# Reordering the projection stage's per-group schedule across TensorE, ScalarE and VectorE

A Trainium2 kernel in raw Bass, reviewed for correctness before it was run.

## The reference

~~~python
import numpy as np
import jax
import jax.numpy as jnp
def _softmax(x, axis=-1):
    return jax.nn.softmax(x, axis=axis)
def _gelu(x):
    return jax.nn.gelu(x, approximate=True)
def _silu(x):
    return jax.nn.silu(x)
def _sigmoid(x):
    return jax.nn.sigmoid(x)
def _layernorm(x, axis=-1, eps=1e-05):
    m = jnp.mean(x, axis=axis, keepdims=True)
    v = jnp.var(x, axis=axis, keepdims=True)
    return (x - m) / jnp.sqrt(v + eps)
def _scatter_add(tgt, idx, src, axis=0):
    return tgt.at[idx].add(src)
def _segment_sum(src, seg, n):
    return jax.ops.segment_sum(src, seg, n)
kernel_name = 'mk_seq_preln_d1_jaxref_r4_96f8ed'
def setup_inputs(seed: int=0):
    np.random.seed(seed)
    _w = jnp.asarray
    def _L0_attn_setup():
        import jax, jax.numpy as jnp
        import numpy as np
        B, T, D = (2, 512, 256)
        H = 16
        HD = D // H
        WINDOW = 128
        N_GLOBAL = 1
        SCALE = 1.0 / np.sqrt(HD)
        def _attend_mask(T):
            idx = jnp.arange(T)
            dist = jnp.abs(idx[:, None] - idx[None, :])
            attend = dist <= WINDOW
            glb = idx < N_GLOBAL
            attend = attend | glb[:, None] | glb[None, :]
            return attend
        key = jax.random.key(seed)
        ks = jax.random.split(key, 5)
        scale_w = 1.0 / np.sqrt(D)
        return {'x': jax.random.normal(ks[0], (B, T, D), dtype=jnp.float32), 'Wq': jax.random.normal(ks[1], (D, D), dtype=jnp.float32) * scale_w, 'Wk': jax.random.normal(ks[2], (D, D), dtype=jnp.float32) * scale_w, 'Wv': jax.random.normal(ks[3], (D, D), dtype=jnp.float32) * scale_w, 'Wo': jax.random.normal(ks[4], (D, D), dtype=jnp.float32) * scale_w}
    _L0_attn_in = _L0_attn_setup()
    def _L0_ffn_setup():
        import jax, jax.numpy as jnp
        import numpy as np
        def _bitlinear(x, w_latent):
            scale = jax.lax.stop_gradient(jnp.clip(jnp.mean(jnp.abs(w_latent), axis=1, keepdims=True), 1e-05, None))
            tern = jnp.clip(jnp.round(w_latent / scale), -1.0, 1.0)
            w = w_latent + jax.lax.stop_gradient(tern - w_latent)
            return x @ (w * scale).T
        key = jax.random.key(seed)
        ks = jax.random.split(key, 6)
        dim, hidden, rank = (256, 1024, 16)
        B, S = (4, 1024)
        x = jax.random.normal(ks[0], (B, S, dim), dtype=jnp.float32)
        w_fc = 0.02 * jax.random.normal(ks[1], (hidden, dim), dtype=jnp.float32)
        w_proj = 0.02 * jax.random.normal(ks[2], (dim, hidden), dtype=jnp.float32)
        u = 0.02 * jax.random.normal(ks[3], (hidden, rank), dtype=jnp.float32)
        v = 0.02 * jax.random.normal(ks[4], (rank, dim), dtype=jnp.float32)
        fast_b = jax.random.normal(ks[5], (rank, rank), dtype=jnp.float32)
        gate = jnp.float32(0.05)
        return {'x': x, 'fast_b': fast_b, 'w_fc': w_fc, 'w_proj': w_proj, 'u': u, 'v': v, 'gate': gate}
    _L0_ffn_in = _L0_ffn_setup()
    _d = {'L0_attn_x': _L0_attn_in['x'], 'L0_attn_Wq': _L0_attn_in['Wq'], 'L0_attn_Wk': _L0_attn_in['Wk'], 'L0_attn_Wv': _L0_attn_in['Wv'], 'L0_attn_Wo': _L0_attn_in['Wo'], 'L0_ffn_fast_b': _L0_ffn_in['fast_b'], 'L0_ffn_w_fc': _L0_ffn_in['w_fc'], 'L0_ffn_w_proj': _L0_ffn_in['w_proj'], 'L0_ffn_u': _L0_ffn_in['u'], 'L0_ffn_v': _L0_ffn_in['v'], 'L0_ffn_gate': _L0_ffn_in['gate']}
    _x0 = _d['L0_attn_x']
    _d['L0_attn_x'] = jax.random.normal(jax.random.fold_in(jax.random.key(seed), 1), (4, 2048, 256), dtype=_x0.dtype)
    del _x0
    return _d
def reference(L0_attn_x, L0_attn_Wq, L0_attn_Wk, L0_attn_Wv, L0_attn_Wo, L0_ffn_fast_b, L0_ffn_w_fc, L0_ffn_w_proj, L0_ffn_u, L0_ffn_v, L0_ffn_gate):
    def _L0_attn_ref(x, Wq, Wk, Wv, Wo):
        import jax, jax.numpy as jnp
        import numpy as np
        B, T, D = (2, 512, 256)
        H = 16
        HD = D // H
        WINDOW = 128
        N_GLOBAL = 1
        SCALE = 1.0 / np.sqrt(HD)
        def _attend_mask(T):
            idx = jnp.arange(T)
            dist = jnp.abs(idx[:, None] - idx[None, :])
            attend = dist <= WINDOW
            glb = idx < N_GLOBAL
            attend = attend | glb[:, None] | glb[None, :]
            return attend
        Bb, Tt, Dd = x.shape
        q = (x @ Wq.T).reshape(Bb, Tt, H, HD).transpose(0, 2, 1, 3)
        k = (x @ Wk.T).reshape(Bb, Tt, H, HD).transpose(0, 2, 1, 3)
        v = (x @ Wv.T).reshape(Bb, Tt, H, HD).transpose(0, 2, 1, 3)
        attend = _attend_mask(Tt)
        logits = jnp.einsum('bhqd,bhkd->bhqk', q, k) * SCALE
        logits = jnp.where(attend[None, None, :, :], logits, -jnp.inf)
        weights = jax.nn.softmax(logits, axis=-1)
        weights = jnp.nan_to_num(weights)
        out = jnp.einsum('bhqk,bhkd->bhqd', weights, v)
        out = out.transpose(0, 2, 1, 3).reshape(Bb, Tt, Dd)
        return out @ Wo.T
    def _L0_ffn_ref(x, fast_b, w_fc, w_proj, u, v, gate):
        import jax, jax.numpy as jnp
        import numpy as np
        def _bitlinear(x, w_latent):
            scale = jax.lax.stop_gradient(jnp.clip(jnp.mean(jnp.abs(w_latent), axis=1, keepdims=True), 1e-05, None))
            tern = jnp.clip(jnp.round(w_latent / scale), -1.0, 1.0)
            w = w_latent + jax.lax.stop_gradient(tern - w_latent)
            return x @ (w * scale).T
        h = _bitlinear(x, w_fc) + gate * (x @ v.T @ fast_b.T @ u.T)
        r = jnp.maximum(h, 0.0)
        return _bitlinear(r * r, w_proj)
    x = L0_attn_x
    x = x + _L0_attn_ref(_layernorm(x, axis=-1), L0_attn_Wq, L0_attn_Wk, L0_attn_Wv, L0_attn_Wo)
    x = x + _L0_ffn_ref(_layernorm(x, axis=-1), L0_ffn_fast_b, L0_ffn_w_fc, L0_ffn_w_proj, L0_ffn_u, L0_ffn_v, L0_ffn_gate)
    return x
_drawn_inputs = setup_inputs
def setup_inputs(seed=0):
    import zlib
    import numpy as np
    out = dict(_drawn_inputs(seed))
    spreads = {}
    factors = {'L0_ffn_fast_b': 8.0, 'L0_ffn_u': 8.0, 'L0_ffn_v': 8.0}
    for name, (base, spread) in spreads.items():
        noise = np.random.default_rng([zlib.crc32(name.encode()), seed]).standard_normal(out[name].shape)
        drawn = base * np.exp(spread * noise) if base else spread * noise
        out[name] = jnp.asarray(drawn.astype(out[name].dtype))
    for name, factor in factors.items():
        out[name] = (out[name] * factor).astype(out[name].dtype)
    return out
~~~

## The kernel before

This version passed the check below.

Parts that the change does not touch are left out, as marked.

~~~python
from contextlib import ExitStack
import numpy as np
import concourse.bass as bass
from concourse import mybir
ACT = mybir.ActivationFunctionType
ALU = mybir.AluOpType
AX = mybir.AxisListType
F32 = mybir.dt.float32
F32R = mybir.dt.float32r
BF16 = mybir.dt.bfloat16
P = 128
B, T, D = 4, 2048, 256
H, HD = 16, 16
HID = 1024
RANK = 16
N = B * T
KT = D // P
GT = 512
TB = GT // P
G = N // GT
GB = T // GT
VW = HD + 1
VROW = H * VW
EPS = 1e-5
QSCALE = 1.0 / float(np.sqrt(HD))
NEG = -3.0e38
ROUND = 4
DMA = 16
HIGH, MID, LOW = 0, 1, 2
K_SLOTS = (HIGH, MID, LOW, HIGH, MID, HIGH)
Q_SLOTS = (HIGH, HIGH, HIGH, MID, MID, LOW)
SLOT_ROWS = len(K_SLOTS) * HD
SHIFT_ROWS = 3
NQ = 4
UPG = H // NQ
UNITS = G * UPG
UPB = GB * UPG
WIN = GT + 2 * P
class Group:
    def __init__(self, i, k):
        self.g = i * ROUND + k
        self.par, self.half = k % 2, i * (ROUND // 2) + k // 2
        self.ring, self.turn = k % 4, i * (ROUND // 4) + k // 4
def wait(eng, sem, value):
    if isinstance(value, int) and value <= 0:
        return
    eng.wait_ge(sem, value)
class Turn:
# ... lines 49 to 53 left out
    def wait(self, value):
        self.looped = self.looped or not isinstance(value, int)
        if self.looped and isinstance(value, int):
            self.eng.wait_ge(self.sem, value)
        else:
            self.eng.wait_ge(self.sem, self.value)
            self.eng.reg_add(self.value, self.value, self.step)
def sweep(eng, body, lags):
    def fixed(it):
        return lambda lag: Group(0, it - lag) if 0 <= it - lag < G else None
    first = -(-lags // ROUND)
    for it in range(first * ROUND):
# ... lines 66 to 76 left out
class Norm:
    STEPS = 9
    def __init__(self, nc, ctx, name):
        def sb(n, shape):
            return ctx.enter_context(nc.sbuf_tensor(f"{name}_{n}", shape, F32))
# ... lines 82 to 89 left out
        self.s_step = ctx.enter_context(nc.semaphore(f"{name}_step"))
        self.s_sd = ctx.enter_context(nc.semaphore(f"{name}_sd"))
        self.s_back = ctx.enter_context(nc.semaphore(f"{name}_back"))
    def begin(self, v):
        self.stats_turn = Turn(v, self.s_step, f"{self.name}_stats_turn", 1, 3)
    def front(self, v, x, q):
        par, base = q.par, q.g * 3
        for t in range(TB):
# ... lines 98 to 105 left out
    def root(self, a, q):
        a.wait_ge(self.s_step, q.g * 3 + 3)
        a.activation(self.sd[:, q.par, :], self.ve[:, q.par, :], ACT.Sqrt).then_inc(self.s_sd, 1)
    def back(self, v, x, xn, q):
        par, base = q.par, q.g * 6
        v.wait_ge(self.s_sd, q.g + 1)
        v.reciprocal(self.r0[:], self.sd[:, par, :]).then_inc(self.s_back, 1)
        v.wait_ge(self.s_back, base + 1)
        v.tensor_tensor(self.t0[:], self.ve[:, par, :], self.r0[:], ALU.mult).then_inc(self.s_back, 1)
        v.wait_ge(self.s_back, base + 2)
        v.tensor_tensor(self.t0[:], self.t0[:], self.r0[:], ALU.mult).then_inc(self.s_back, 1)
        v.wait_ge(self.s_back, base + 3)
        v.tensor_scalar(self.t0[:], self.t0[:], -0.5, 1.5, ALU.mult, ALU.add).then_inc(self.s_back, 1)
        v.wait_ge(self.s_back, base + 4)
        v.tensor_tensor(self.rs[:], self.t0[:], self.r0[:], ALU.mult).then_inc(self.s_back, 1)
        v.wait_ge(self.s_back, base + 5)
        for t in range(TB):
            ins = v.tensor_scalar(xn[:, t, :], x[:, t, :], self.mv[:, par, t, 0:1], self.rs[:, t:t + 1],
                                  ALU.subtract, ALU.mult)
        ins.then_inc(self.s_back, 1)
    def done(self, q):
        return q.g * 6 + 6
def three_pass(pe, out, lhs_hi, lhs_lo, rhs_hi, rhs_lo):
# ... lines 129 to 134 left out
def stage_project(nc, x, weights, qk_dram, kf_dram, va_dram):
    with ExitStack() as ctx:
        def sb(name, shape, dt=F32):
            return ctx.enter_context(nc.sbuf_tensor(f"p_{name}", shape, dt))
        def sem(name):
            return ctx.enter_context(nc.semaphore(f"p_{name}"))
        ident = sb("ident", [P, P])
        w_in = sb("w_in", [P, 3, KT, D])
        wt_hi = sb("wt_hi", [P, 3, KT, D], F32R)
        wt_lo = sb("wt_lo", [P, 3, KT, D], F32R)
        xb = sb("x", [P, 4, TB, D])
        xn = sb("xn", [P, 2, TB, D])
        xt_hi = sb("xt_hi", [P, 2, KT, GT], F32R)
        xt_lo = sb("xt_lo", [P, 2, KT, GT], F32R)
        parts = sb("parts", [P, 2, 2 * KT, 3, GT], BF16)
        rest = sb("rest", [P, 2 * KT, GT])
        kf = sb("kf", [P, 2, KT, GT])
        va = sb("va", [P, 2, TB, H, VW])
        banks = [ctx.enter_context(nc.psum_tensor(f"p_bank{i}", [P, GT], F32)) for i in range(8)]
        t_bank, qk_bank, v_bank = banks[0:2], banks[2:6], banks[6:8]
        norm = Norm(nc, ctx, "n1")
        s_w, s_id, s_ones = sem("weights_in"), sem("ident"), sem("ones")
        s_wt, s_whi, s_wlo = sem("w_turned"), sem("w_hi"), sem("w_lo")
        s_x = [sem(f"x_in{i}") for i in range(4)]
        s_t, s_hi, s_lo = sem("turned"), sem("xt_hi"), sem("xt_lo")
        s_qk, s_v = sem("qk"), sem("v")
        s_kf, s_high, s_rest, s_mid, s_low, s_vout = (
            sem("kf"), sem("high"), sem("rest"), sem("mid"), sem("low"), sem("v_out"))
        s_out = [sem("out0"), sem("out1")]
        STORES = 8
        x_v = x.rearrange("b (g t p) d -> (b g) p t d", t=TB, p=P)
        LN, LT, LP = 1, 2, 3
        block = ctx.enter_context(nc.Block())
        @block.sync
        def _(sp):
            for w in range(3):
                sp.dma_start(w_in[:, w], weights[w].rearrange("(m p) k -> p m k", p=P)).then_inc(s_w, DMA)
            def body(at):
                if q := at(0):
                    wait(sp, norm.s_back, (q.g - 4) * 6 + 6)
                    sp.dma_start(xb[:, q.ring], x_v[bass.ds(q.g, 1)].rearrange("a p t d -> (a p) t d")
                                 ).then_inc(s_x[q.ring], DMA)
                if q := at(LP):
                    sp.wait_ge(s_kf, q.g * 2 + 2)
                    sp.wait_ge(s_low, q.g * 4 + 4)
                    cols = bass.ds(q.g * GT, GT)
                    for s in range(2):
                        for part in range(3):
                            sp.dma_start(qk_dram[s, part, :, cols].rearrange("(m p) t -> p m t", p=P),
                                         parts[:, q.par, KT * s:KT * s + KT, part, :]).then_inc(s_out[q.par], DMA)
                    sp.dma_start(kf_dram[:, cols].rearrange("(m p) t -> p m t", p=P),
                                 kf[:, q.par]).then_inc(s_out[q.par], DMA)
                    sp.wait_ge(s_vout, q.g * 2 + 2)
                    sp.dma_start(va_dram[cols, :].rearrange("(t p) n -> p t n", p=P),
                                 va[:, q.par].rearrange("p t h e -> p t (h e)")).then_inc(s_out[q.par], DMA)
            sweep(sp, body, LP)
            for par in range(2):
                sp.wait_ge(s_out[par], DMA * STORES * (G // 2))
        @block.gpsimd
        def _(pool):
            pool.memset(va[:, :, :, :, HD:VW], 1.0).then_inc(s_ones, 1)
            identity(pool, ident[:], s_id)
            def body(at):
                if q := at(LP):
                    for u in range(2 * KT):
                        pool.wait_ge(s_mid, q.g * 4 + u + 1)
                        pool.tensor_tensor(parts[:, q.par, u, LOW, :], rest[:, u, :],
                                           parts[:, q.par, u, MID, :], ALU.subtract).then_inc(s_low, 1)
            sweep(pool, body, LP)
        @block.tensor
        def _(pe):
            pe.wait_ge(s_id, 2)
            for w in range(3):
                pe.wait_ge(s_w, 3 * DMA)
                for k in range(KT):
                    for m in range(KT):
                        ins = pe.transpose(banks[w][:, k * D + m * P:k * D + m * P + P],
                                           w_in[:, w, m, k * P:k * P + P], ident[:])
                ins.then_inc(s_wt, 1)
            pe.wait_ge(s_wlo, 3)
            def body(at):
                if q := at(LT):
                    pe.wait_ge(norm.s_back, norm.done(q))
                    for k in range(KT):
                        wait(pe, s_lo, (q.g - 1) * KT + k + 1)
                        for t in range(TB):
                            ins = pe.transpose(t_bank[k][:, t * P:t * P + P],
                                               xn[:, q.par, t, k * P:k * P + P], ident[:])
                        ins.then_inc(s_t, 1)
                if q := at(LP):
                    pe.wait_ge(s_lo, q.g * KT + KT)
                    xh = [xt_hi[:, q.par, k, :] for k in range(KT)]
                    xl = [xt_lo[:, q.par, k, :] for k in range(KT)]
                    for u in range(2 * KT):
                        w, m = u // KT, (u % KT) * P
                        wait(pe, s_rest, (q.g - 1) * 4 + u + 1)
                        three_pass(pe, qk_bank[u][:], [wt_hi[:, w, k, m:m + P] for k in range(KT)],
                                   [wt_lo[:, w, k, m:m + P] for k in range(KT)], xh, xl).then_inc(s_qk, 1)
                    for c in range(2):
                        wait(pe, s_vout, (q.g - 1) * 2 + c + 1)
                        for t in range(2):
                            cut = slice((2 * c + t) * P, (2 * c + t + 1) * P)
                            ins = three_pass(pe, v_bank[c][:, t * D:t * D + D], [a[:, cut] for a in xh],
                                             [a[:, cut] for a in xl], [wt_hi[:, 2, k, :] for k in range(KT)],
                                             [wt_lo[:, 2, k, :] for k in range(KT)])
                        ins.then_inc(s_v, 1)
            sweep(pe, body, LP)
        @block.scalar
        def _(act):
            for w in range(3):
                act.wait_ge(s_wt, w + 1)
                act.activation(wt_hi[:, w].rearrange("p k n -> p (k n)"), banks[w][:], ACT.Copy).then_inc(s_whi, 1)
            def mid(q, u):
                act.wait_ge(s_rest, q.g * 4 + u + 1)
                act.activation(parts[:, q.par, u, MID, :], rest[:, u, :], ACT.Copy).then_inc(s_mid, 1)
            def body(at):
                if q := at(LN):
                    norm.root(act, q)
                if q := at(LT):
                    wait(act, s_v, (q.g - 2) * 2 + 2)
                    for k in range(KT):
                        act.wait_ge(s_t, q.g * KT + k + 1)
                        act.activation(xt_hi[:, q.par, k, :], t_bank[k][:], ACT.Copy).then_inc(s_hi, 1)
                if q := at(LP):
                    wait(act, s_out[q.par], q.half * DMA * STORES)
                    for u in range(2 * KT):
                        act.wait_ge(s_qk, q.g * 4 + u + 1)
                        if u >= KT:
                            act.activation(kf[:, q.par, u - KT, :], qk_bank[u][:], ACT.Copy).then_inc(s_kf, 1)
                        act.activation(parts[:, q.par, u, HIGH, :], qk_bank[u][:], ACT.Copy,
                                       scale=QSCALE if u < KT else 1.0).then_inc(s_high, 1)
                        if u:
                            mid(q, u - 1)
                    mid(q, 2 * KT - 1)
                    if isinstance(q.g, int) and q.g == 0:
                        act.wait_ge(s_ones, 1)
                    for c in range(2):
                        act.wait_ge(s_v, q.g * 2 + c + 1)
                        for t in range(2):
                            ins = act.activation(va[:, q.par, 2 * c + t, :, 0:HD],
                                                 v_bank[c][:, t * D:t * D + D].rearrange("p (h e) -> p h e", h=H),
                                                 ACT.Copy)
                        ins.then_inc(s_vout, 1)
            sweep(act, body, LP)
        @block.vector
        def _(dve):
            norm.begin(dve)
            for w in range(3):
                dve.wait_ge(s_whi, w + 1)
                dve.tensor_tensor(wt_lo[:, w].rearrange("p k n -> p (k n)"), banks[w][:],
                                  wt_hi[:, w].bitcast(F32).rearrange("p k n -> p (k n)"),
                                  ALU.subtract).then_inc(s_wlo, 1)
            def body(at):
                if q := at(LN):
                    dve.wait_ge(s_x[q.ring], (q.turn + 1) * DMA)
                    norm.front(dve, xb[:, q.ring], q)
                if q := at(LT):
                    for k in range(KT):
                        dve.wait_ge(s_hi, q.g * KT + k + 1)
                        dve.tensor_tensor(xt_lo[:, q.par, k, :], t_bank[k][:], xt_hi[:, q.par, k, :].bitcast(F32),
                                          ALU.subtract).then_inc(s_lo, 1)
                if q := at(LP):
                    for u in range(2 * KT):
                        dve.wait_ge(s_high, q.g * 4 + u + 1)
                        wait(dve, s_low, (q.g - 1) * 4 + u + 1)
                        dve.scalar_tensor_tensor(out=rest[:, u, :], in0=qk_bank[u][:],
                                                 scalar=QSCALE if u < KT else 1.0,
                                                 in1=parts[:, q.par, u, HIGH, :],
                                                 op0=ALU.mult, op1=ALU.subtract).then_inc(s_rest, 1)
                if q := at(LN):
                    wait(dve, s_t, (q.g - 2) * KT + KT)
                    norm.back(dve, xb[:, q.ring], xn[:, q.par], q)
            sweep(dve, body, LP)
class Unit:
    def __init__(self, b, i):
        self.i, self.gi, self.hq = i, i // UPG, i % UPG
        self.n = b * UPB + i
        self.g = b * GB + self.gi
        self.batch = b
        self.gpar = self.gi % 2
        self.ghalf = b * (GB // 2) + self.gi // 2
        self.upar = i % 2
        self.uhalf = b * (UPB // 2) + i // 2
def march(eng, body, lags):
    def step(b, i):
        def at(lag):
            j = i - lag
            if j >= 0:
                return Unit(b, j) if not isinstance(b, int) or b < B else None
            if isinstance(b, int) and b == 0:
                return None
            return Unit(b - 1, j + UPB)
        return at
    for i in range(UPB):
        body(step(0, i))
    with eng.Fori(1, B) as b:
        for i in range(UPB):
            body(step(b, i))
    for i in range(lags):
        body(step(B, i))
SCORE_TILES = ((0, 0, 1, 0, 3), (0, 3, -1, 0, 1),
               (1, 0, 0, 0, 2), (1, 2, 3, 2, 2),
               (2, 0, 4, 3, 1), (2, 1, 2, 1, 3))
HEAD_COLS = 3 * GT
CUT_LOW = ((0, 1), (6, 1), (8, 2))
CUT_HIGH = ((2, 2), (5, 1), (11, 1))
SUM_ORDER = (1, 2, 0, 3, -1, 4)
CHUNK = 2 * GT
CHUNKS = NQ * HEAD_COLS // CHUNK
TILES = NQ * TB
TURN_OF_TILE = tuple(j + 1 if j < 2 else j + 2 for j in range(TILES))
TURN_OF_M, TURN_OF_S = 0, 3
L_KEY0, L_MAX, L_SHIFT, L_SCORE, L_SUM, L_OUT = 2, 3, 4, 5, 6, 7
def in_group(gi, kb):
    return not (gi == 0 and kb == -1) and not (gi == GB - 1 and kb == TB)
def stage_attend(nc, qk_dram, va_dram, o_dram):
    with ExitStack() as ctx:
        def sb(name, shape, dt=F32):
            return ctx.enter_context(nc.sbuf_tensor(f"a_{name}", shape, dt))
        def sem(name):
            return ctx.enter_context(nc.semaphore(f"a_{name}"))
# ... lines 356 to 360 left out
        k0 = sb("k0", [P, H], BF16)
        ident = sb("ident", [P, P])
        band = sb("band", [P, 3 * P + 1], BF16)
        gate0 = sb("gate0", [P, NQ, TB])
# ... lines 365 to 377 left out
        score = [ctx.enter_context(nc.psum_tensor(f"a_score{i}", [P, CHUNK], F32)) for i in range(2)]
        sum_bank = [ctx.enter_context(nc.psum_tensor(f"a_sum{i}", [P, GT], F32)) for i in range(2)]
        turn = [ctx.enter_context(nc.psum_tensor(f"a_turn{i}", [P, GT], F32)) for i in range(2)]
        s_init, s_pool = sem("init"), sem("pool_init")
        s_load = [[sem(f"qk_in{g}{q}") for q in range(UPG)] for g in range(2)]
        s_v, s_v0 = [sem("v_in0"), sem("v_in1")], sem("v0_in")
        s_row = [sem("row0"), sem("row1")]
        s_k0 = sem("k0")
# ... lines 386 to 395 left out
        LOADS = 2 * len(K_SLOTS)
        block = ctx.enter_context(nc.Block())
        def window(gi):
            return (1 if gi == 0 else 0), (TB + 1 if gi == GB - 1 else TB + 2)
        @block.sync
        def _(sp):
            def body(at):
                if u := at(0):
# ... lines 404 to 408 left out
                    for s in range(len(K_SLOTS)):
# ... lines 410 to 413 left out
                        sp.dma_start(qw[u.gpar][u.hq][r, :, :],
                                     qk_dram[0, Q_SLOTS[s], h0 * HD:(h0 + NQ) * HD, queries]
                                     .rearrange("(h d) t -> d h t", d=HD)).then_inc(s_load[u.gpar][u.hq], DMA)
                if (u := at(L_MAX)) and u.hq == 0:
                    wait(sp, s_sum, (u.n - UPG * 2) + UPG)
                    lo, hi = window(u.gi)
                    sp.dma_start(vw[:, u.gpar, lo:hi, :],
                                 va_dram[bass.ds(u.g * GT + (lo - 1) * P, (hi - lo) * P), :]
                                 .rearrange("(w p) n -> p w n", p=P)).then_inc(s_v[u.gpar], DMA)
                if (u := at(L_SCORE)) and u.i == 0:
                    wait(sp, s_t0, u.n)
                    sp.dma_start(v0[:], va_dram[bass.ds(u.batch * T, 1), :].to_broadcast((P, VROW))
                                 ).then_inc(s_v0, DMA)
                if u := at(L_SHIFT):
                    sp.wait_ge(s_shift, u.n * 4 + 4)
                    for part in range(SHIFT_ROWS):
                        row = qw[u.gpar][u.hq][SLOT_ROWS + part:SLOT_ROWS + part + 1, :, :]
                        sp.dma_start(row.rearrange("s h (t q) -> s (h t) q", q=P),
                                     shift[:, u.upar, part, :]).then_inc(s_row[u.upar], DMA)
                if (u := at(L_OUT)) and u.hq == UPG - 1:
                    sp.wait_ge(s_o, u.n + 1)
                    sp.dma_start(o_dram[bass.ds(u.g * GT, GT), :].rearrange("(t p) d -> p t d", p=P),
# ... lines 436 to 440 left out
        def _(pool):
            identity(pool, ident[:], s_pool)
            pool.memset(band[:], 0.0).then_inc(s_pool, 1)
            pool.wait_ge(s_pool, 3)
# ... lines 445 to 484 left out
        def _(pe):
            pe.wait_ge(s_init, 5)
            pe.wait_ge(s_pool, 2)
            def body(at):
                um, ux, us, up, uo = at(L_SHIFT), at(L_MAX), at(L_SCORE), at(L_SUM), at(L_OUT)
                def bank_read(turn_no):
# ... lines 491 to 493 left out
                    elif turn_no == TURN_OF_M + 2:
                        if um:
                            pe.wait_ge(s_m_read, um.n + 1)
                    elif turn_no == TURN_OF_S + 2 and uo:
                        pe.wait_ge(s_s_read, uo.n + 1)
                    elif ux:
                        tile = max(j for j in range(TILES) if TURN_OF_TILE[j] in (turn_no - 2, turn_no - 4))
                        pe.wait_ge(s_tile_read, ux.n * TILES + tile + 1)
                    elif um:
                        pe.wait_ge(s_tile_read, UNITS * TILES)
                    else:
                        pe.wait_ge(s_s_read, uo.n)
                def maxima_turned():
                    if um:
                        pe.wait_ge(s_d0, um.n + 1)
                        bank_read(TURN_OF_M)
                        pe.transpose(turn[TURN_OF_M % 2][:, 0:P], mx[:, um.hq, :], ident[:]).then_inc(s_m, 1)
                def sums_turned():
                    if uo:
                        pe.wait_ge(s_sumout, uo.n + 1)
                        bank_read(TURN_OF_S)
                        for t in range(TB):
                            ins = pe.transpose(turn[TURN_OF_S % 2][:, t * P:t * P + P],
                                               sums[:, uo.upar, t * P:t * P + P], ident[:])
                        ins.then_inc(s_s, 1)
                def max_tile(j):
# ... lines 520 to 527 left out
                    bank_read(k)
                    lo = P if ux.gi == 0 and t == 0 else 0
                    hi = 2 * P if ux.gi == GB - 1 and t == TB - 1 else 3 * P
                    q, kk = qw[ux.gpar][ux.hq], kw[ux.gpar][ux.hq]
                    lhs = q[0:SLOT_ROWS, h, t * P:t * P + P]
                    pe.matmul(turn[k % 2][:, lo:hi], lhs, kk[0:SLOT_ROWS, h, t * P + lo:t * P + hi],
                              start=True, stop=True)
                    key = ux.hq * NQ + h
                    pe.matmul(turn[k % 2][:, hi:hi + 1], lhs, k0[0:SLOT_ROWS, key:key + 1],
                              start=True, stop=True).then_inc(s_tile, 1)
                def score_bank(n):
# ... lines 539 to 546 left out
                    q, kk = qw[us.gpar][us.hq], kw[us.gpar][us.hq]
                    tiles = [x for x in SCORE_TILES if x[0] == third and in_group(us.gi, x[2])]
                    for _, col, kb, qb, m in tiles:
                        ins = pe.matmul(
# ... lines 551 to 555 left out
                def sum_block(o):
# ... lines 557 to 559 left out
                    if o == 0:
                        pe.wait_ge(s_cut, up.n + 1)
                        wait(pe, s_sumout, up.n - 1)
                        if up.hq == 0:
                            pe.wait_ge(s_v[up.gpar], (up.ghalf + 1) * DMA)
                    last = [x for x in SUM_ORDER if in_group(up.gi, x)][-1]
                    if in_group(up.gi, kb):
# ... lines 567 to 593 left out
        def _(act):
            def body(at):
                if u := at(L_OUT):
                    act.wait_ge(s_sum, u.n + 1)
                    wait(act, s_s, u.n - 1)
                    act.activation(sums[:, u.upar, :], sum_bank[u.upar][:], ACT.Copy).then_inc(s_sumout, 1)
                us, ud = at(L_SCORE), at(L_SHIFT)
                for c in range(CHUNKS):
                    if us:
# ... lines 603 to 605 left out
                        act.activation(pe_w[:, us.upar, c * CHUNK:(c + 1) * CHUNK], score[c % 2][:], ACT.Exp
                                       ).then_inc(s_exp, 1)
                    if ud and c == 0:
                        act.wait_ge(s_d0, ud.n + 1)
                        wait(act, s_num, ud.n - 3)
# ... lines 611 to 614 left out
        def _(dve):
# ... lines 616 to 626 left out
            def body(at):
# ... lines 628 to 633 left out
                if um:
# ... lines 635 to 640 left out
                    dve.scalar_tensor_tensor(out=neg[:, 0, :], in0=t_in, scalar=-1.0, in1=high,
                                             op0=ALU.mult, op1=ALU.subtract).then_inc(s_m_read, 1)
                    dve.wait_ge(s_m_read, um.n + 1)
                    dve.tensor_copy(mid, neg[:, 0, :]).then_inc(s_shift, 1)
                    dve.wait_ge(s_shift, um.n * 4 + 2)
                    dve.tensor_tensor(neg[:, 1, :], neg[:, 0, :], mid, ALU.subtract).then_inc(s_shift, 1)
                    dve.wait_ge(s_shift, um.n * 4 + 3)
                    dve.tensor_copy(low, neg[:, 1, :]).then_inc(s_shift, 1)
# ... lines 649 to 687 left out
def stage_row_zero(nc, qk_dram, kf_dram, va_dram, o_dram):
    CH = T // GT
    NB = T // P
    QR = 32
    RUN = 32
    with ExitStack() as ctx:
        def sb(name, shape, dt=F32):
            return ctx.enter_context(nc.sbuf_tensor(f"z_{name}", shape, dt))
        def sem(name):
            return ctx.enter_context(nc.semaphore(f"z_{name}"))
# ... lines 698 to 714 left out
        scores = ctx.enter_context(nc.psum_tensor("z_scores", [P, T], F32))
        turned = ctx.enter_context(nc.psum_tensor("z_turned", [P, 2, GT], F32))
        sums = ctx.enter_context(nc.psum_tensor("z_sums", [P, GT], F32))
        total = ctx.enter_context(nc.psum_tensor("z_total", [P, GT], F32))
# ... lines 719 to 724 left out
        def _(sp):
# ... lines 726 to 732 left out
            for b in range(B):
                sp.dma_start(va[:, b], va_dram[b * T:(b + 1) * T, :].rearrange("(n p) e -> p n e", p=P)
                             ).then_inc(s_v, DMA)
            sp.wait_ge(s_row, 1)
            sp.dma_start(o_dram[0:N:T, :], row[:].rearrange("b h e -> b (h e)")).then_inc(s_out, DMA)
            sp.wait_ge(s_out, DMA)
        @block.gpsimd
        def _(pool):
# ... lines 741 to 746 left out
            for b in range(B):
                pool.affine_select(out=own[:], in_=own[:], compare_op=ALU.not_equal, fill=1.0, base=-QR * b,
                                   pattern=[[-1, H], [0, VW]], channel_multiplier=1).then_inc(s_pool, 1)
                pool.wait_ge(s_pool, count[1] + 2 + b)
            pool.memset(ident[:], 1.0).then_inc(s_pool, 1)
            pool.wait_ge(s_pool, count[1] + 6)
            pool.affine_select(out=ident[:], in_=ident[:], compare_op=ALU.is_equal, fill=0.0, base=0,
                               pattern=[[-1, P]], channel_multiplier=1).then_inc(s_pool, 1)
            assert count[1] + 7 == 3 * (KT + 1) + 7
        POOL_DONE = 3 * (KT + 1) + 7
        @block.vector
        def _(dve):
            dve.memset(qd[:], 0.0).then_inc(s_qd, 1)
            dve.wait_ge(s_q, 3 * KT * DMA)
            dve.wait_ge(s_pool, POOL_DONE)
            dve.tensor_tensor(q0[:], qp[:, HIGH], qp[:, MID], ALU.add).then_inc(s_qd, 1)
            dve.wait_ge(s_qd, 2)
            dve.tensor_tensor(q0[:], q0[:], qp[:, LOW], ALU.add).then_inc(s_qd, 1)
# ... lines 765 to 790 left out
        def _(pe):
# ... lines 792 to 800 left out
            for n in range(NB // TB):
# ... lines 802 to 805 left out
                ins.then_inc(s_turn, 1)
            pe.wait_ge(s_v, B * DMA)
            pe.wait_ge(s_wt, NB // TB)
            for n in range(NB):
# ... lines 810 to 816 left out
def stage_feed(nc, x, o_dram, wo, fast_b, w_fc, w_proj, u, v, gate, out):
    MH = HID // P
    with ExitStack() as ctx:
        def sb(name, shape, dt=F32):
            return ctx.enter_context(nc.sbuf_tensor(f"f_{name}", shape, dt))
        def sem(name):
            return ctx.enter_context(nc.semaphore(f"f_{name}"))
# ... lines 824 to 849 left out
        banks = [ctx.enter_context(nc.psum_tensor(f"f_bank{i}", [P, GT], F32)) for i in range(8)]
# ... lines 851 to 864 left out
        WEIGHTS = 7
        block = ctx.enter_context(nc.Block())
        LA, LX, LF, LB = 1, 2, 3, 4
        @block.sync
        def _(sp):
# ... lines 870 to 879 left out
            def body(at):
                if q := at(LB):
                    sp.wait_ge(s_fin, q.g * KT + KT)
                    sp.dma_start(out_v[bass.ds(q.g, 1)].rearrange("a p t d -> (a p) t d"), xb[:, q.ring]
                                 ).then_inc(s_out[q.ring], DMA)
                if q := at(0):
                    wait(sp, s_ot, (q.g - 2) * KT + KT)
                    sp.dma_start(ob[:, q.par], o_dram[bass.ds(q.g * GT, GT), :]
                                 .rearrange("(t p) d -> p t d", p=P)).then_inc(s_o[q.par], DMA)
                    wait(sp, s_out[q.ring], q.turn * DMA)
                    sp.dma_start(xb[:, q.ring], x_v[bass.ds(q.g, 1)].rearrange("a p t d -> (a p) t d")
                                 ).then_inc(s_x[q.ring], DMA)
            sweep(sp, body, LB)
            for i in range(4):
# ... lines 894 to 907 left out
        def _(pe):
# ... lines 909 to 914 left out
            ins.then_inc(s_pt, 1)
            pe.transpose(banks[1][:, 0:P], u_in[:].rearrange("p m r -> p (m r)"), ident[:]).then_inc(s_pt, 1)
            pe.wait_ge(s_prep, 1)
            pe.matmul(banks[2][:, 0:D], fb_rep[:].rearrange("a m b -> a (m b)"), v_in[:],
# ... lines 919 to 944 left out
            def body(at):
                qa, qx, qf, qb = at(LA), at(LX), at(LF), at(LB)
                def back():
                    if not qb:
                        return
                    pe.wait_ge(s_yc, qb.g * KT + KT)
                    for c in range(2):
                        if qf:
                            pe.wait_ge(s_lo, qf.g * KT + c + 1)
                        wait(pe, s_fin, qb.g * KT)
                        for t in range(2):
                            for m in range(KT):
                                ins = pe.transpose(t_bank[c][:, t * D + m * P:t * D + m * P + P],
                                                   yt[:, m, (2 * c + t) * P:(2 * c + t + 1) * P], ident[:])
                        ins.then_inc(s_back, 1)
                def turn_o():
                    if not qa:
                        return
                    pe.wait_ge(s_o[qa.par], (qa.half + 1) * DMA)
                    for k in range(KT):
                        if qb:
                            pe.wait_ge(s_fin, qb.g * KT + k + 1)
                        else:
                            wait(pe, s_lo, (qa.g - 2) * KT + k + 1)
                            wait(pe, s_otc, (qa.g - 1) * KT + k + 1)
                        for t in range(TB):
# ... lines 971 to 973 left out
                def turn_norm():
                    if not qx:
                        return
                    pe.wait_ge(norm.s_back, norm.done(qx))
                    for k in range(KT):
                        if qa:
# ... lines 980 to 997 left out
                def hidden(j):
                    if not qf:
                        return
                    if j == 0:
                        pe.wait_ge(s_lo, qf.g * KT + KT)
                    wait(pe, s_r, qf.g * MH + j - 1)
                    three_pass(pe, h_bank[j % 2][:], [w1_hi[:, k, j * P:j * P + P] for k in range(KT)],
                               [w1_lo[:, k, j * P:j * P + P] for k in range(KT)],
                               [xt_hi[:, qf.par, k, :] for k in range(KT)],
                               [xt_lo[:, qf.par, k, :] for k in range(KT)]).then_inc(s_h, 1)
                def output(j):
                    if not qf:
# ... lines 1010 to 1031 left out
        def _(act):
            act.wait_ge(s_pt, 1)
            act.activation(wo_t[:].rearrange("p k n -> p (k n)"), banks[0][:], ACT.Copy).then_inc(s_pc, 1)
            act.wait_ge(s_pt, 2)
            act.activation(u_t[:], banks[1][:, 0:P], ACT.Copy).then_inc(s_pc, 1)
            act.wait_ge(s_pc, 2)
            for m in range(MH):
                act.activation(u_m[:, m, :], u_t[:], ACT.Copy, scale=tile_of[:, m:m + 1]).then_inc(s_pc, 1)
            for n in range(4):
                act.wait_ge(s_pt, 2 + n + 1)
                k, c = n // 2, n % 2 * GT
                act.activation(w1_hi[:, k, c:c + GT], banks[n % 2][:], ACT.Copy).then_inc(s_w1hi, 1)
            for n in range(4):
                act.wait_ge(s_pt, 6 + n + 1)
# ... lines 1046 to 1052 left out
            def body(at):
                qa, qx, qf, qb = at(LA), at(LX), at(LF), at(LB)
                for j in range(MH):
# ... lines 1056 to 1059 left out
                    if j == 1 and qa:
                        for k in range(KT):
                            act.wait_ge(s_ot, qa.g * KT + k + 1)
                            wait(act, s_a, (qa.g - 1) * 2 + 2)
                            act.activation(ot[:, k, :], t_bank[k][:], ACT.Copy).then_inc(s_otc, 1)
                    if j == 3 and qx:
                        norm.root(act, qx)
                if qx:
                    for k in range(KT):
                        act.wait_ge(s_xt, qx.g * KT + k + 1)
                        wait(act, s_h, (qx.g - 2) * MH + MH)
                        act.activation(xt_hi[:, qx.par, k, :], t_bank[k][:], ACT.Copy).then_inc(s_hi, 1)
                if qf:
                    act.wait_ge(s_y, qf.g * MH + MH)
                    wait(act, s_back, (qf.g - 1) * KT + KT)
                    for m in range(KT):
                        act.activation(yt[:, m, :], y_bank[m][:], ACT.Copy, scale=mag2[:, m:m + 1]).then_inc(s_yc, 1)
            sweep(act, body, LB)
        @block.vector
        def _(dve):
# ... lines 1080 to 1110 left out
            for n in range(4):
                k, c = n // 2, n % 2 * GT
                dve.wait_ge(s_w1hi, n + 1)
                dve.tensor_tensor(w1_lo[:, k, c:c + GT], banks[n % 2][:], w1_hi[:, k, c:c + GT].bitcast(F32),
                                  ALU.subtract).then_inc(s_pc, 1)
            def low_of_squares(q, j):
                dve.wait_ge(s_r2hi, q.g * MH + j + 1)
# ... lines 1118 to 1120 left out
            def body(at):
                qa, qx, qf, qb = at(LA), at(LX), at(LF), at(LB)
                if qb:
                    for c in range(2):
                        dve.wait_ge(s_back, qb.g * KT + c + 1)
                        rows = xb[:, qb.ring, 2 * c:2 * c + 2, :].rearrange("p t d -> p (t d)")
                        dve.tensor_tensor(rows, t_bank[c][:], rows, ALU.add).then_inc(s_fin, 1)
                for j in range(MH):
                    if qf:
# ... lines 1130 to 1136 left out
                    if j == MH - 3 and qx:
                        for k in range(KT):
                            dve.wait_ge(s_hi, qx.g * KT + k + 1)
                            dve.tensor_tensor(xt_lo[:, qx.par, k, :], t_bank[k][:],
                                              xt_hi[:, qx.par, k, :].bitcast(F32), ALU.subtract).then_inc(s_lo, 1)
                if qa:
                    dve.wait_ge(s_x[qa.ring], (qa.turn + 1) * DMA)
                    for c in range(2):
                        dve.wait_ge(s_a, qa.g * 2 + c + 1)
# ... lines 1146 to 1148 left out
def layer(nc, x, wq, wk, wv, wo, fast_b, w_fc, w_proj, u, v, gate, out):
    qk_dram = nc.dram_tensor("qk_parts", [2, 3, D, N], BF16, kind="Internal").ap()
    kf_dram = nc.dram_tensor("k_whole", [D, N], F32, kind="Internal").ap()
    va_dram = nc.dram_tensor("v_ones", [N, VROW], F32, kind="Internal").ap()
    o_dram = nc.dram_tensor("attention", [N, D], F32, kind="Internal").ap()
# ... lines 1154 to 1157 left out
_INS = ["x", "Wq", "Wk", "Wv", "Wo", "fast_b", "w_fc", "w_proj", "u", "v", "gate"]
def kernel(**inputs):
# ... lines 1160 to 1163 left out
    for name in _INS:
# ... lines 1165 to 1169 left out
        args.append(nc.dram_tensor(f"in_{name}", a.shape, mybir.dt.from_np(a.dtype), kind="ExternalInput").ap())
    out = nc.dram_tensor("out", (B, T, D), F32, kind="ExternalOutput").ap()
# ... lines 1172 to 1175 left out
~~~

## The change

The change reorders the work in `stage_project` so that the engines wait less on one another within a trip. The normalisation root and back half move to the start of the trip at lag `LT`, and the front half moves to the end. The transposes of the next group and their high/low split sit in the middle of the current group's four Q/K projections. ScalarE emits the HIGH part of each Q/K bank first, so that VectorE can start on the remainder sooner.

~~~diff
--- before.py
+++ after.py
@@ -212,25 +212,31 @@
                                            w_in[:, w, m, k * P:k * P + P], ident[:])
                 ins.then_inc(s_wt, 1)
             pe.wait_ge(s_wlo, 3)
             def body(at):
-                if q := at(LT):
-                    pe.wait_ge(norm.s_back, norm.done(q))
-                    for k in range(KT):
-                        wait(pe, s_lo, (q.g - 1) * KT + k + 1)
-                        for t in range(TB):
-                            ins = pe.transpose(t_bank[k][:, t * P:t * P + P],
-                                               xn[:, q.par, t, k * P:k * P + P], ident[:])
-                        ins.then_inc(s_t, 1)
-                if q := at(LP):
+                def turn():
+                    if q := at(LT):
+                        pe.wait_ge(norm.s_back, norm.done(q))
+                        for k in range(KT):
+                            wait(pe, s_lo, (q.g - 1) * KT + k + 1)
+                            for t in range(TB):
+                                ins = pe.transpose(t_bank[k][:, t * P:t * P + P],
+                                                   xn[:, q.par, t, k * P:k * P + P], ident[:])
+                            ins.then_inc(s_t, 1)
+                q = at(LP)
+                if q:
                     pe.wait_ge(s_lo, q.g * KT + KT)
                     xh = [xt_hi[:, q.par, k, :] for k in range(KT)]
                     xl = [xt_lo[:, q.par, k, :] for k in range(KT)]
-                    for u in range(2 * KT):
+                for u in range(2 * KT):
+                    if u == KT:
+                        turn()
+                    if q:
                         w, m = u // KT, (u % KT) * P
                         wait(pe, s_rest, (q.g - 1) * 4 + u + 1)
                         three_pass(pe, qk_bank[u][:], [wt_hi[:, w, k, m:m + P] for k in range(KT)],
                                    [wt_lo[:, w, k, m:m + P] for k in range(KT)], xh, xl).then_inc(s_qk, 1)
+                if q:
                     for c in range(2):
                         wait(pe, s_vout, (q.g - 1) * 2 + c + 1)
                         for t in range(2):
                             cut = slice((2 * c + t) * P, (2 * c + t + 1) * P)
@@ -247,25 +253,28 @@
             def mid(q, u):
                 act.wait_ge(s_rest, q.g * 4 + u + 1)
                 act.activation(parts[:, q.par, u, MID, :], rest[:, u, :], ACT.Copy).then_inc(s_mid, 1)
             def body(at):
-                if q := at(LN):
+                if q := at(LT):
                     norm.root(act, q)
-                if q := at(LT):
-                    wait(act, s_v, (q.g - 2) * 2 + 2)
-                    for k in range(KT):
-                        act.wait_ge(s_t, q.g * KT + k + 1)
-                        act.activation(xt_hi[:, q.par, k, :], t_bank[k][:], ACT.Copy).then_inc(s_hi, 1)
-                if q := at(LP):
+                q = at(LP)
+                if q:
                     wait(act, s_out[q.par], q.half * DMA * STORES)
-                    for u in range(2 * KT):
+                for u in range(2 * KT):
+                    if q:
                         act.wait_ge(s_qk, q.g * 4 + u + 1)
+                        act.activation(parts[:, q.par, u, HIGH, :], qk_bank[u][:], ACT.Copy,
+                                       scale=QSCALE if u < KT else 1.0).then_inc(s_high, 1)
                         if u >= KT:
                             act.activation(kf[:, q.par, u - KT, :], qk_bank[u][:], ACT.Copy).then_inc(s_kf, 1)
-                        act.activation(parts[:, q.par, u, HIGH, :], qk_bank[u][:], ACT.Copy,
-                                       scale=QSCALE if u < KT else 1.0).then_inc(s_high, 1)
-                        if u:
-                            mid(q, u - 1)
+                    if u == KT - 1 and (t := at(LT)):
+                        wait(act, s_v, (t.g - 2) * 2 + 2)
+                        for k in range(KT):
+                            act.wait_ge(s_t, t.g * KT + k + 1)
+                            act.activation(xt_hi[:, t.par, k, :], t_bank[k][:], ACT.Copy).then_inc(s_hi, 1)
+                    if q and u:
+                        mid(q, u - 1)
+                if q:
                     mid(q, 2 * KT - 1)
                     if isinstance(q.g, int) and q.g == 0:
                         act.wait_ge(s_ones, 1)
                     for c in range(2):
@@ -284,27 +293,28 @@
                 dve.tensor_tensor(wt_lo[:, w].rearrange("p k n -> p (k n)"), banks[w][:],
                                   wt_hi[:, w].bitcast(F32).rearrange("p k n -> p (k n)"),
                                   ALU.subtract).then_inc(s_wlo, 1)
             def body(at):
-                if q := at(LN):
-                    dve.wait_ge(s_x[q.ring], (q.turn + 1) * DMA)
-                    norm.front(dve, xb[:, q.ring], q)
                 if q := at(LT):
-                    for k in range(KT):
-                        dve.wait_ge(s_hi, q.g * KT + k + 1)
-                        dve.tensor_tensor(xt_lo[:, q.par, k, :], t_bank[k][:], xt_hi[:, q.par, k, :].bitcast(F32),
-                                          ALU.subtract).then_inc(s_lo, 1)
-                if q := at(LP):
-                    for u in range(2 * KT):
+                    wait(dve, s_t, (q.g - 2) * KT + KT)
+                    norm.back(dve, xb[:, q.ring], xn[:, q.par], q)
+                q = at(LP)
+                for u in range(2 * KT):
+                    if q:
                         dve.wait_ge(s_high, q.g * 4 + u + 1)
                         wait(dve, s_low, (q.g - 1) * 4 + u + 1)
                         dve.scalar_tensor_tensor(out=rest[:, u, :], in0=qk_bank[u][:],
                                                  scalar=QSCALE if u < KT else 1.0,
                                                  in1=parts[:, q.par, u, HIGH, :],
                                                  op0=ALU.mult, op1=ALU.subtract).then_inc(s_rest, 1)
+                    if u == KT - 1 and (t := at(LT)):
+                        for k in range(KT):
+                            dve.wait_ge(s_hi, t.g * KT + k + 1)
+                            dve.tensor_tensor(xt_lo[:, t.par, k, :], t_bank[k][:],
+                                              xt_hi[:, t.par, k, :].bitcast(F32), ALU.subtract).then_inc(s_lo, 1)
                 if q := at(LN):
-                    wait(dve, s_t, (q.g - 2) * KT + KT)
-                    norm.back(dve, xb[:, q.ring], xn[:, q.par], q)
+                    dve.wait_ge(s_x[q.ring], (q.turn + 1) * DMA)
+                    norm.front(dve, xb[:, q.ring], q)
             sweep(dve, body, LP)
 class Unit:
     def __init__(self, b, i):
         self.i, self.gi, self.hq = i, i // UPG, i % UPG
~~~

## The check

The check is the build for the chip, then a run in the instruction-level simulator with its race detector on. The run must end, and the outputs must be finite and agree with the reference within bounds. The ways it can end:

A. it passes
B. a data race: two accesses to the same memory (SBUF, PSUM or DRAM) that nothing orders, a PSUM bank conflict among them
C. a semaphore race: a wait that different increments can meet, or an increment or clear that is not ordered with a wait and can change what the wait sees
D. deadlock or hang: instructions wait on each other for ever, whether the build finds the cycle, the simulator stops, or the run times out
E. NaN or inf turns up in an output or on the way
F. wrong values: finite, but they differ from the reference by more than the check allows
G. a read of memory that was never written or still holds another tile's data, or an access out of bounds
H. the build refuses the kernel: no space, an operand or instruction that the hardware rules do not allow, or a check of the builder such as low-precision accumulation
I. the chip stops the program with an error

## The review, before the run

Notation: in trip `it`, p = it-3 (LP), t = it-2 (LT), n = it-1 (LN). KT = 2.

**Deadlock.** One steady trip can be walked through.
- ACT `root(t)` needs `s_step` 3t+3, from `front(t)` at the end of DVE's previous trip.
- DVE `back(t)` needs that root and `s_t` 2(t-2)+2.
- PE runs u=0,1 on last trip's `s_lo` and `s_rest`. `turn()` then needs `back(t)`, which DVE ran first in this trip.
- ACT reaches `xt_hi` after HIGH 0 and 1. DVE reaches `xt_lo` after rest 0 and 1, neither of which needs the turn.
- `mid(q, 0)` comes after `xt_hi` and needs only rest 0.
- SP's load of group g needs `back(g-4)`, which is in DVE trip g-2.

No cycle exists. In prologue trip 2, p is absent and t=0 still runs on all three engines.

**Safe buffers.**
- `xn`: `wait(dve, s_t, (q.g - 2) * KT + KT)` orders reuse.
- `xt_hi`/`xt_lo`: `wait(act, s_v, (t.g - 2) * 2 + 2)` covers group t-2's matmuls. DVE inherits this through `s_hi`.
- `t_bank`: PE waits for `s_lo` of t-1. ACT and DVE reads are serialised by `s_hi`.
- `ve`, `mv`, `sd`: two-deep. `front(n)` follows `back(n-2)` and the chained `s_back` waits, those of `back(n-1)` included. `root(t)` follows `front(t)`, which follows `back(t-2)`.
- `xb`: four-deep, released by `s_back`.
- `rest`: released by `s_low`, which follows `s_mid`.
- `kf`, `parts`, `va`: reuse is guarded by `s_out`.

**Counts.** Per group: `s_qk` 4, `s_high` 4, `s_rest` 4, `s_kf` 2, `s_t`/`s_hi`/`s_lo` 2, `s_step` 3, `s_back` 6. All match their waits. `Turn` is still called in group order.

**Least trusted: `qk_bank[u]` for u = 2, 3.** Its readers are ACT HIGH, ACT `kf` and DVE `rest`. Previously `kf` was copied first and HIGH second. The `s_high` increment on HIGH therefore also meant that `kf` had finished with the bank.

Now HIGH comes first and raises `s_high`. The very next ACT instruction is `act.activation(kf[:, q.par, u - KT, :], qk_bank[u][:], ACT.Copy)`. DVE's `dve.wait_ge(s_high, q.g * 4 + u + 1)` is met at the same moment, and its `scalar_tensor_tensor` reads `in0=qk_bank[u][:]`.

Both read the same full [128, 512] fp32 bank on all quadrants, and nothing orders them. `s_kf` is waited on only by SP. The Trainium skill's "PSUM — Partial Sum Buffer" page counts ScalarE and VectorE reads of one bank and quadrant as a collision, even read against read. In p=0, u=2, DVE has finished `xt_lo` or is about to, so actual overlap is likely. This recurs for two banks in each of 16 groups.

The release to PE has the same gap. PE rewrites the bank after `wait(pe, s_rest, (q.g - 1) * 4 + u + 1)`. That follows HIGH but no longer follows `kf`.

In most trips `turn()` hides this. Before u=2 it waits for `s_back` of the new t, which follows ACT's root, which is later in ACT order than the previous group's `kf`.

In the last trip, p = 15 and t = 16 does not exist, so `turn()` issues nothing. PE at u=2 has waited only for `s_lo` 32 and `s_rest` 14·4+3 = 59. Neither covers `kf` of group 14, u=2, so a PE write and an ACT read of one bank are unordered. At u=3 the wait for 60 covers `kf` u=2 of group 14 but not `kf` u=3.

**Numerics.** The arithmetic is unchanged, so nothing beyond the ordering fault would alter values. No new operands, dtypes or allocations appear.

Restoring `kf` before HIGH closes both gaps. The alternative is to make both DVE's read and PE's rewrite wait for `s_kf`.

Chances: A 9%, B 84%, C 1%, D 2%, E 0.5%, F 1.5%, G 0.5%, H 1%, I 0.5%.

Forecast: B

## The result

The version failed with a data race.

~~~text
PsumBankConflict: PSUM bank conflict (core 0): DVE READ(p_bank4) and the earlier Activation READ(p_bank4) both use PSUM bank 4, partitions 0-31, and nothing orders them: the earlier instruction is Activation instruction #14 and engine DVE is only synchronized with Activation instructions through #13. Two engines may not access one 2048-byte PSUM bank within the same 32-partition quadrant at the same time, reads included and whether or not their bytes overlap (here partitions 0-127 on Activation and 0-127 on DVE): the bank is one single-ported RAM per partition and the hardware does not arbitrate. On trn2 the NEFF runs to completion and NRT reports TRAINIUM_NC_ERROR_TYPE_PSUM_COLLISION (NRT_EXEC_COMPLETED_WITH_ERR, code 1004), a colliding read can return corrupted data and a colliding Activation or DVE write is mostly dropped; measured for every pairing of a PE write, an Activation read or write and a DVE read or write in one block, clean across quadrants and across banks. Order the two with a semaphore wait, or put them on different banks. (neuron-cc's scheduler fences such pairs, in a pass concourse does not run; Tile serializes the accesses to each PSUM bank.)
Prior Instruction I-1161 : ACT Activation out=[dt.float32@p_kf_set:[[2048, 128], [1, 512]]] in=[dt.float32@p_bank4_set:[[512, 128], [1, 512]], 0, 1, 0] func=ActivationFunctionType.Copy  update:S[p_kf]++1
Current Instruction I-1600 : DVE TensorScalarPtr wait:S[p_high]>=3 out=[dt.float32@p_rest_set+1024:[[2048, 128], [1, 512]]] in=[dt.float32@p_bank4_set:[[512, 128], [1, 512]], 1, dt.bfloat16@p_parts_set+3072:[[12288, 128], [1, 512]]] op0=AluOpType.mult reverse0=False op1=AluOpType.subtract reverse1=False apply_transpose=False is_tensor_scalar_addr=False is_scalar_tensor_tensor=True is_tensor_tensor_scan=False negate_second_output=False  update:S[p_rest]++1
~~~

## The repair

A later version passed the same check. Against the failing version:

~~~diff
--- before.py
+++ after.py
@@ -256,22 +256,22 @@
             def body(at):
                 if q := at(LT):
                     norm.root(act, q)
                 q = at(LP)
                 if q:
                     wait(act, s_out[q.par], q.half * DMA * STORES)
                 for u in range(2 * KT):
                     if q:
                         act.wait_ge(s_qk, q.g * 4 + u + 1)
+                        if u >= KT:
+                            act.activation(kf[:, q.par, u - KT, :], qk_bank[u][:], ACT.Copy).then_inc(s_kf, 1)
                         act.activation(parts[:, q.par, u, HIGH, :], qk_bank[u][:], ACT.Copy,
                                        scale=QSCALE if u < KT else 1.0).then_inc(s_high, 1)
-                        if u >= KT:
-                            act.activation(kf[:, q.par, u - KT, :], qk_bank[u][:], ACT.Copy).then_inc(s_kf, 1)
                     if u == KT - 1 and (t := at(LT)):
                         wait(act, s_v, (t.g - 2) * 2 + 2)
                         for k in range(KT):
                             act.wait_ge(s_t, t.g * KT + k + 1)
                             act.activation(xt_hi[:, t.par, k, :], t_bank[k][:], ACT.Copy).then_inc(s_hi, 1)
                     if q and u:
                         mid(q, u - 1)
                 if q:
                     mid(q, 2 * KT - 1)
~~~

## Why

**The fault.** The change swaps two adjacent ScalarE instructions for u = 2 and u = 3. Before, `act.activation(kf[:, q.par, u - KT, :], qk_bank[u][:], ACT.Copy).then_inc(s_kf, 1)` came first, and the HIGH copy with `.then_inc(s_high, 1)` came second. After the change, HIGH raises `s_high` and the `kf` copy follows it.

VectorE's remainder step reads the same bank through `in0=qk_bank[u][:]`. Its gate on ScalarE for that bank is `dve.wait_ge(s_high, q.g * 4 + u + 1)`. In the old order an `s_high` count covered both ScalarE reads of the bank, because HIGH was the last of them. In the new order it covers HIGH but not the `kf` copy of that bank. `s_kf` is waited on only by `sp.wait_ge(s_kf, q.g * 2 + 2)`, so nothing orders `kf` against VectorE.

**The message in numbers.** The wait `S[p_high]>=3` solves q.g * 4 + u + 1 = 3, so g = 0 and u = 2. The operand offsets agree: `p_rest_set+1024` is 2 · 512, and `p_parts_set+3072` is 2 · 3 · 512. `qk_bank` is `banks[2:6]`, so `qk_bank[2]` is `p_bank4`.

ScalarE's instructions, waits left out, can be counted from one:
- three `wt_hi` copies are 1 to 3;
- trip 2 (t = 0) adds the root and two `xt_hi` copies, 4 to 6;
- trip 3 (t = 1, p = 0) adds the root (7), HIGH for u = 0 and u = 1 (8, 9), two `xt_hi` copies (10, 11), `mid(q, 0)` (12), HIGH for u = 2 (13) and `kf` (14).

VectorE is "only synchronized with Activation instructions through #13", which is HIGH. The conflicting read is #14, which is `kf`. Both read the whole bank on all 128 partitions.

Units 0 and 1 are free of this conflict because `if u >= KT` gives them no second ScalarE read.

**The repair.** It moves the two `kf` lines back above HIGH and changes nothing else in the hunk shown. HIGH for u = 2 is then instruction 14 and `kf` is 13, so `s_high` reaching 3 covers both. This restores a real order; it does not merely quiet the checker.

It also restores the release to TensorE. `wait(pe, s_rest, (q.g - 1) * 4 + u + 1)` implies the remainder step, which implies HIGH, which now implies `kf` again.

**What is not involved.** The `turn()` placement in TensorE, the root at `LT`, the `xt_hi` copies inside the u loop, and VectorE's `back` first and `front` last are all left unchanged by the repair diff. The repaired version passes with them.

**What is not settled.** The output shown reports one conflict. The same gap at u = 3 and in later groups follows from the code but was not shown by a run. Neither was the TensorE rewrite of the bank in the last trip, where `turn()` issues nothing. Keeping HIGH first and making VectorE wait on `s_kf` as well as `s_high` for u = 2 and 3 would also supply an order; not run.

## On a chip

It could do harm on a chip. The Trainium skill's "PSUM — Partial Sum Buffer" page reports, as measured on trn2, that a ScalarE read and a VectorE read of one bank and quadrant at once raise `PSUM_COLLISION` (status 1004) and mostly return wrong data. Here the completion of HIGH releases VectorE just as ScalarE moves on to `kf`, but no chip run is shown, so the actual overlap in time is inferred from the code.

## The review in hindsight

The forecast was right and named the instruction pair, the bank's users and the repair. The deciding step was to list every reader of `qk_bank[u]` and ask what the `s_high` increment still proved after the swap. The line "`s_kf` is waited on only by SP" closed the last way out, and the skill's rule on read-against-read collisions turned two harmless-looking reads into a conflict.

One remark was beside the point. "In p=0, u=2, DVE has finished `xt_lo` or is about to, so actual overlap is likely" argues from timing that was never counted. The race detector's message rests on a missing order ("nothing orders them"), not on a measured overlap. The second gap, the last-trip rewrite by TensorE, is sound by its counts (`s_lo` 32, `s_rest` 59) but no run shown reports it.

## What to carry to other kernels

When two instructions on one engine are swapped, and one of them signals a semaphore, check what the increment used to prove about the other. Here the detector took a ScalarE increment to cover ScalarE's instructions up to the one that carries it and none after (a DMA's increment does not in general cover earlier DMAs in this way), so a single signal that hands a PSUM bank to another engine belongs on the last access of that bank, or on a later compute instruction or an explicit drain of the same engine. Count reads as accesses: a ScalarE read and a VectorE read of the same bank and quadrant that nothing orders are a conflict, even though neither changes the data.
